# A change to a kernel

A Trainium2 kernel in raw Bass. Each change is traced through the code before it is run; then its result is given, and at the end why.

## The inputs

The reference program's inputs, by name, type and shape:

~~~text
dense_ctx: float32 [512, 16]
ids: int32 [512, 39]
tbl_0: float32 [125000, 16]
tbl_1: float32 [125000, 16]
tbl_2: float32 [1250, 16]
tbl_3: float32 [1250, 16]
tbl_4: float32 [12500, 16]
tbl_5: float32 [1000, 16]
tbl_6: float32 [1250, 16]
tbl_7: float32 [125000, 16]
tbl_8: float32 [1000, 16]
tbl_9: float32 [1000, 16]
tbl_10: float32 [1000, 16]
tbl_11: float32 [1250, 16]
tbl_12: float32 [1250, 16]
tbl_13: float32 [1250, 16]
tbl_14: float32 [1250, 16]
tbl_15: float32 [1250, 16]
tbl_16: float32 [12500, 16]
tbl_17: float32 [1000, 16]
tbl_18: float32 [12500, 16]
tbl_19: float32 [1000, 16]
tbl_20: float32 [1250, 16]
tbl_21: float32 [125000, 16]
tbl_22: float32 [125000, 16]
tbl_23: float32 [125000, 16]
tbl_24: float32 [1250, 16]
tbl_25: float32 [125000, 16]
tbl_26: float32 [125000, 16]
tbl_27: float32 [1000, 16]
tbl_28: float32 [125000, 16]
tbl_29: float32 [12500, 16]
tbl_30: float32 [12500, 16]
tbl_31: float32 [1000, 16]
tbl_32: float32 [1250, 16]
tbl_33: float32 [12500, 16]
tbl_34: float32 [12500, 16]
tbl_35: float32 [125000, 16]
tbl_36: float32 [1250, 16]
tbl_37: float32 [125000, 16]
tbl_38: float32 [1250, 16]
W_top1: float32 [400, 512]
b_top1: float32 [512]
W_top2: float32 [512, 256]
b_top2: float32 [256]
W_top3: float32 [256, 1]
L0_rec_W0: float32 [128, 1521]
L0_rec_b0: float32 [128]
L0_rec_W1: float32 [128, 4992]
L0_rec_b1: float32 [128]
L0_rec_W2: float32 [128, 4992]
L0_rec_b2: float32 [128]
~~~

## The kernel

This version passes the check below. Parts that the changes do not touch are left out, as marked.

~~~python
from contextlib import ExitStack
import concourse.bass as bass
from concourse import mybir
F32 = mybir.dt.float32
F32R = mybir.dt.float32r
I32 = mybir.dt.int32
ALU = mybir.AluOpType
ACT = mybir.ActivationFunctionType
AX = mybir.AxisListType
P = 128
BATCH, FIELDS, DIM, HID = 512, 39, 16, 128
CTX = 16
TOP1, TOP2 = 512, 256
TILE_B = P // DIM
TILES = 4
GROUP_B = TILE_B * TILES
GROUP_N = P * TILES
GROUPS = BATCH // GROUP_B
NT = GROUPS * TILES
QUARTERS = P // GROUP_B
PER_Q = -(-FIELDS // QUARTERS)
SHORT_Q = FIELDS - PER_Q * (QUARTERS - 1)
COLS = QUARTERS * PER_Q
REPS, CHUNKS = 3, 7
ROWS = REPS * FIELDS
LAST_ROWS = 2 * FIELDS
HALF = (FIELDS - 1) // 2
BANK_F = 4
BANKS = -(-FIELDS // BANK_F)
LAST_F = FIELDS - BANK_F * (BANKS - 1)
GRAM = FIELDS + 1
ACT_BANKS = (1, 2, 4, 5, 7, 8, 9)
DVE_BANKS = (0, 3, 6)
N_ACT, N_DVE = len(ACT_BANKS), len(DVE_BANKS)
ACT_RING, DVE_RING = 4, 2
RING = ACT_RING + DVE_RING
N_ACC = 2
BEGINS = DVE_BANKS[0:N_ACC]
PARTS = N_ACC * BANK_F + 1
DVE_ORDER = (("sum before", 8), ("scale", 0), ("sum before", 9), ("scale", 3), ("sum", 1), ("sum", 2),
             ("sum", 4), ("fold before", 0), ("scale", 6), ("sum", 5), ("sum", 7), ("sum", 6))
SUM_ORDER = (1, 2, 4, 5, 7, 6, 8, 9)
N_SUM = len(SUM_ORDER)
GRAM_AT = 3
GRAM_COPY_AT = 4
GATHERS_OF_TILE = (2, 4, 4, 0)
LAYER0_SLOTS = ((0, 4), (0, 9), (1, 4), (1, 8), (2, 4), (2, 9), (3, 4))
HIGH_SLOT = (3, 4)
FIRST_LAYER0_SLOTS = ((1, 8), (2, 0), (2, 2), (2, 5), (2, 8), (3, 1), (3, 4))
FIRST_DIMS_SLOT, FIRST_THREE_SLOT = (0, 9), (2, 3)
NEXT_TURN_SLOT, NEXT_COPY_SLOT = (0, 0), (0, 0)
NEXT_DIMS = 3
# ... lines 53 to 55 left out
LOW_AT = 4
Z0_AT = 6
DIMS_SLOT = (0, 2)
THREE_SLOT = (2, 0)
TURN_SLOT = (2, 6)
COPY_SLOT = (2, 7)
WARM = 24
DIMS_TURN = 7
EARLY = 4
PLAIN = 8
SPLIT_RING = 4
CTX_AT = (0, 32, 64)
CTX_ROWS = CTX_AT[2] + CTX
H1_AT, H2_AT = 0, TOP1 // P
CTX_TURN_SLOT, CTX_COPY_SLOT = (1, 1), (1, 2)
def fields_of(m):
    return BANK_F if m < BANKS - 1 else LAST_F
def tower(nc, dense_ctx, ids, table, bases, W_top1, b_top1, W_top2, b_top2, W_top3,
          W0, b0, W1, b1, W2, b2, out):
    ctx = ExitStack()
    with ctx:
        def sb(name, shape, dt=F32):
            return ctx.enter_context(nc.sbuf_tensor(name, shape, dt))
        def pb(name):
            return ctx.enter_context(nc.psum_tensor(name, [P, 512], F32))
        def sem(name):
            return ctx.enter_context(nc.semaphore(name))
# ... lines 83 to 86 left out
        idx = [sb(f"idx{u}", [P, PER_Q], I32) for u in range(2)]
        emb = [sb(f"emb{u}", [P, PER_Q, DIM]) for u in range(2)]
        embq = [sb(f"embq{u}", [P, DIM, PER_Q]) for u in range(2)]
        embt = sb("embt", [2 * GROUP_B, DIM, COLS])
        x0t = [sb(f"x0t{u}", [P, TILES, COLS]) for u in range(2)]
        x0a = sb("x0a", [P, TILES, COLS])
        x0t3 = sb("x0t3", [P, TILES, ROWS])
        x0r = sb("x0r", [ROWS, GROUP_N])
        late = sb("late", [P, CHUNKS * GROUP_N])
        x1h = [sb(f"x1h{u}", [P, GROUP_N], F32R) for u in range(2)]
        x1l = [sb(f"x1l{u}", [P, GROUP_N], F32R) for u in range(2)]
        w0t = sb("w0t", [ROWS, CHUNKS, HID])
        w1h = sb("w1h", [P, FIELDS * HID], F32R)
        w1l = sb("w1l", [P, FIELDS * HID], F32R)
        w2t = sb("w2t", [P, FIELDS, HID])
        b1c = sb("b1c", [P, HID])
        acc = [sb(f"acc{u}", [P, HID, PARTS]) for u in range(2)]
        x2 = [sb(f"x2_{u}", [P, HID]) for u in range(2)]
        bdiag = [sb(f"bdiag{u}", [P, TILE_B, GRAM]) for u in range(2)]
        spare = [sb(f"spare{i}", [P, BATCH], F32R) for i in range(8)]
        ctx_w = sb("ctx_w", [CTX_ROWS, TOP1], F32R)
        ctx_x = sb("ctx_x", [CTX_ROWS, BATCH], F32R)
        gram = sb("gram", [P, GRAM, BATCH])
        z0raw = sb("z0raw", [P, BATCH])
        b0c = sb("b0c", [P, 1])
        b2c = sb("b2c", [P, 1])
        b0s = sb("b0s", [P, 1])
        b2s = sb("b2s", [P, 1])
        wt3 = sb("wt3", [P, TOP2 // P])
        bt1 = sb("bt1", [P, TOP1 // P])
        bt2 = sb("bt2", [P, TOP2 // P])
        dctx = sb("dctx", [P, BATCH // P, CTX_ROWS])
        yrow = x0r[0:1, :]
        flat = gram[:, :, :].rearrange("p c b -> p (c b)")
        w1raw = flat[:, 0:FIELDS * HID]
        w0raw = flat[:, 10240:10240 + FIELDS * FIELDS]
        w0sym = flat[:, 12288:12288 + CHUNKS * ROWS]
        pairs = late[0:ROWS, :].rearrange("p (c n) -> p c n", c=CHUNKS)
        wt1 = late[:, 0:3 * TOP1].rearrange("p (c n) -> p c n", c=3)
        wt2 = late[:, 3 * TOP1:3 * TOP1 + TOP1 // P * TOP2].rearrange("p (c n) -> p c n", n=TOP2)
        wt1c = late[0:CTX_ROWS, 5 * GROUP_N:6 * GROUP_N]
        wt1h, wt1l = spare[0:3], spare[3:6]
        z1_at, z2_at = (slice(k * BATCH, (k + 1) * BATCH) for k in range(SPLIT_RING - 2, SPLIT_RING))
        zh = [spare[6][:, :], w1h[:, z1_at], w1h[:, z2_at]]
        zl = [spare[7][:, :], w1l[:, z1_at], w1l[:, z2_at]]
        h1 = [gram[:, H1_AT + c, :] for c in range(TOP1 // P)]
        h2 = [gram[:, H2_AT + c, :] for c in range(TOP2 // P)]
        shifted = [flat[:, 13312 + i * TILES * ROWS:13312 + (i + 1) * TILES * ROWS].rearrange("p (t r) -> p t r", t=TILES)
                   for i in range(4)]
        w2h, w2l = w1h, w1l
        gram_h = [b[:, :] for b in x1h] + [w1h[:, i * BATCH:(i + 1) * BATCH] for i in range(SPLIT_RING - 2)]
        gram_l = [b[:, :] for b in x1l] + [w1l[:, i * BATCH:(i + 1) * BATCH] for i in range(SPLIT_RING - 2)]
        x0d = nc.dram_tensor("x0_scratch", [2, 2 * FIELDS, GROUP_N], F32, kind="Internal").ap()
        yb = [pb(f"yb{i}") for i in range(RING)]
        ya, yd = yb[0:ACT_RING], yb[ACT_RING:RING]
        p0 = pb("p0")
        pq = pb("pq")
        ids_in = sem("ids_in")
        ids_rest = sem("ids_rest")
        idx_ready = sem("idx_ready")
        gathered = [sem(f"gathered{u}") for u in range(2)]
        embq_ready = sem("embq_ready")
        embt_in = sem("embt_in")
        w0_in = sem("w0_in")
        w1_in = sem("w1_in")
        w2_in = [sem(f"w2_in{h}") for h in range(len(W2_PIECES) - 1)]
        w2_turned = sem("w2_turned")
        w2_back = sem("w2_back")
        shifted_ready = sem("shifted_ready")
        shifted_turned = sem("shifted_turned")
        small_in = sem("small_in")
        b1_in = sem("b1_in")
        dense_in = sem("dense_in")
        consts = sem("consts")
        w0_sym = sem("w0_sym")
        w_turned = sem("w_turned")
        w_hi = sem("w_hi")
        w_lo = sem("w_lo")
        sp_waited = sem("sp_waited")
        x0a_in = sem("x0a_in")
        x0t_in = [sem(f"x0t_in{u}") for u in range(2)]
        x0t3_ready = sem("x0t3_ready")
        x0_turned = sem("x0_turned")
        x0r_ready = sem("x0r_ready")
        x0d_out = sem("x0d_out")
        rolled_in = [sem(f"rolled_in{h}") for h in range(2)]
        pairs_ready = sem("pairs_ready")
        l0_done = sem("l0_done")
        x1h_ready = sem("x1h_ready")
        x1l_ready = sem("x1l_ready")
        z0_ready = sem("z0_ready")
        bank_ready = sem("bank_ready")
        act_scaled = sem("act_scaled")
        dve_scaled = sem("dve_scaled")
        summed = sem("summed")
        x2_ready = sem("x2_ready")
        bdiag_ready = sem("bdiag_ready")
        gram_done = sem("gram_done")
        gram_copied = sem("gram_copied")
        w2_high = sem("w2_high")
        w2_low = sem("w2_low")
        gram_high = sem("gram_high")
        gram_low = sem("gram_low")
        gram_used = sem("gram_used")
        z2_done = sem("z2_done")
        late_clear = sem("late_clear")
        dense_split = sem("dense_split")
        ctx_in = sem("ctx_in")
        ctx_turned = sem("ctx_turned")
        ctx_high = sem("ctx_high")
        ctx_low = sem("ctx_low")
        z0_biased = sem("z0_biased")
        z_high = sem("z_high")
        z_low = sem("z_low")
        z2_low = sem("z2_low")
        bias_ready = sem("bias_ready")
        h1_done = sem("h1_done")
        h1_ready = sem("h1_ready")
        h2_done = sem("h2_done")
        h2_ready = sem("h2_ready")
        y_done = sem("y_done")
        y_ready = sem("y_ready")
        y_out = sem("y_out")
        def y_bank(t, m):
            if m in ACT_BANKS:
                return ya[(t * N_ACT + ACT_BANKS.index(m)) % ACT_RING]
            return yd[(t * N_DVE + DVE_BANKS.index(m)) % DVE_RING]
        def sums_by(T, m):
            return T * N_SUM + SUM_ORDER.index(m) + 1
        def at_least(T, n):
            return not isinstance(T, int) or T >= n
        W_BANKS = -(-FIELDS // 4)
        W0_BANKS = -(-CHUNKS // 4)
        TURNS = W0_BANKS + W_BANKS + W2_FIRST
        def w2_columns(b0, b1):
            return slice(4 * b0 * HID, min(4 * b1, FIELDS) * HID)
        def w2_piece(b):
            return sum(b >= cut for cut in W2_PIECES[1:])
        def w2_before(T, m):
            return sum(slot < (T, m) for slot in W2_SLOTS)
        def split_weights(b):
            j = PLAIN + 4 * b
            return j * HID, min(j + 4, FIELDS) * HID
        W2_SPLITS = -(-(FIELDS - PLAIN) // 4)
        w2flat = w2t[:, :, :].rearrange("p j h -> p (j h)")
        def samples(eng, g, u, quarters):
            for h in quarters:
                eng.dma_start(embt[u * GROUP_B:(u + 1) * GROUP_B, :, h * PER_Q:(h + 1) * PER_Q],
                              embq[u][h * GROUP_B:(h + 1) * GROUP_B, :, :]).then_inc(embt_in, 16)
        def columns(eng, dst, u, done, tiles):
            for t in tiles:
                b = u * GROUP_B + t * TILE_B
                eng.dma_start(dst[:, t, :], embt[b:b + TILE_B, :, :]).then_inc(done, 16)
        block = ctx.enter_context(nc.Block())
        @block.sync
        def _(sp):
            sp.dma_start(ids_all[:, 0, :], ids[:, 0, :]).then_inc(ids_in, 16)
            sp.dma_start(ids_all[:, 1:GROUPS, :], ids[:, 1:GROUPS, :]).then_inc(ids_rest, 16)
            sp.dma_start(w0raw, W0).then_inc(w0_in, 16)
            sp.dma_start(w1raw, W1).then_inc(w1_in, 16)
            w = w2_columns(W2_PIECES[0], W2_PIECES[1])
            sp.dma_start(w2flat[:, w], W2[:, w]).then_inc(w2_in[0], 16)
            with nc.allow_non_contiguous_dma(reason="a few bias columns"):
                sp.dma_start(wt3[:, :], W_top3.rearrange("(c p) n -> p (c n)", p=P)).then_inc(small_in, 16)
                sp.dma_start(bt1[:, :], b_top1.rearrange("(c p) -> p c", p=P)).then_inc(small_in, 16)
                sp.dma_start(bt2[:, :], b_top2.rearrange("(c p) -> p c", p=P)).then_inc(small_in, 16)
            def store_fields(g, u):
                sp.wait_ge(x0r_ready, g + 1)
                sp.dma_start(x0d[u, :, :], x0r[0:2 * FIELDS, :]).then_inc(x0d_out, 16)
            def load_rolled(g, u):
                sp.wait_ge(x0d_out, g * 16)
                for h, (c0, c1) in enumerate(((0, EARLY), (EARLY, CHUNKS))):
                    if h == 1 and at_least(g, 1):
                        sp.wait_ge(l0_done, g)
                    for q in range(REPS):
                        n = c1 - c0 - (1 if q == REPS - 1 and c1 == CHUNKS else 0)
                        first = x0d[u, c0 + CHUNKS * q:c0 + CHUNKS * q + FIELDS, :]
                        row = first.ap[0][0]
                        src = bass.AP(first.tensor, first.offset, [[row, FIELDS], [row, n], [1, GROUP_N]])
                        sp.dma_start(pairs[q * FIELDS:(q + 1) * FIELDS, c0:c0 + n, :], src).then_inc(rolled_in[h], 16)
            def early_columns(g, u):
                if at_least(g, 1):
                    sp.wait_ge(x0t3_ready, g)
                    sp.sem_inc(sp_waited, 1)
                sp.wait_ge(embt_in, (g + 1) * (16 * QUARTERS))
                columns(sp, x0a, u, x0a_in, range(TILES))
            def load_w2(h):
                w = w2_columns(W2_PIECES[h], W2_PIECES[h + 1])
                sp.dma_start(w2flat[:, w], W2[:, w]).then_inc(w2_in[h], 16)
            def prepare(g, u):
                sp.wait_ge(embq_ready, g + 1)
                samples(sp, g, u, range(QUARTERS))
                early_columns(g, u)
                if isinstance(g, int) and g == 2:
                    load_w2(1)
                store_fields(g, u)
                load_rolled(g, u)
            def period(g, u, more=2):
                if more > 0:
                    if at_least(g, 1):
                        sp.wait_ge(act_scaled, g * (TILES * N_ACT))
                        sp.sem_inc(sp_waited, 1)
                        sp.wait_ge(dve_scaled, g * (TILES * N_DVE))
                        sp.sem_inc(sp_waited, 1)
                        sp.wait_ge(bdiag_ready, g * TILES)
                    columns(sp, x0t[1 - u], 1 - u, x0t_in[1 - u], range(TILES))
                if more > 1:
                    prepare(g + 2, u)
# ... lines 295 to 316 left out
            for at in CTX_AT:
                sp.dma_start(wt1c[at:at + CTX, :], W_top1[3 * P:3 * P + CTX, :]).then_inc(dense_in, 16)
            sp.dma_start(wt2, W_top2.rearrange("(c p) n -> p c n", p=P)).then_inc(dense_in, 16)
            sp.wait_ge(y_ready, 1)
            sp.dma_start(out.rearrange("b n -> n b"), yrow).then_inc(y_out, 16)
            sp.wait_ge(y_out, 16)
        @block.gpsimd
        def _(pool):
            def rows_of(g, u):
                pool.tensor_tensor(idx[u][:, 0:SHORT_Q], ids_all[:, g, 0:SHORT_Q] if isinstance(g, int) else
                                   ids_all[:, bass.ds(g, 1), 0:SHORT_Q].rearrange("p g i -> p (g i)"),
                                   base[:, 0:SHORT_Q], ALU.add).then_inc(idx_ready, 1)
                n = (QUARTERS - 1) * GROUP_B
                pool.tensor_tensor(idx[u][0:n, SHORT_Q:PER_Q], ids_all[0:n, g, SHORT_Q:PER_Q] if isinstance(g, int) else
                                   ids_all[0:n, bass.ds(g, 1), SHORT_Q:PER_Q].rearrange("p g i -> p (g i)"),
                                   base[0:n, SHORT_Q:PER_Q], ALU.add).then_inc(idx_ready, 1)
            def gather(u, i):
                n = P if i < SHORT_Q else (QUARTERS - 1) * GROUP_B
                pool.indirect_dma_start(emb[u][0:n, i, :], None, table[:, :],
                                        bass.IndirectOffsetOnAxis(idx[u][0:n, i:i + 1], 0)).then_inc(gathered[u], 16)
# ... lines 337 to 371 left out
            def spread(g, t, u):
                T = g * TILES + t
                if t == 0:
                    pool.wait_ge(x0t_in[u], (g + 2 - u) * (8 * TILES))
                if at_least(T, 2):
                    pool.wait_ge(gram_done, T - 1)
                pool.tensor_tensor(bdiag[t % 2][:, :, 0:FIELDS],
                                   mask[:, :, None].to_broadcast([P, TILE_B, FIELDS]),
                                   x0t[u][:, t, None, 0:FIELDS].to_broadcast([P, TILE_B, FIELDS]),
                                   ALU.mult).then_inc(bdiag_ready, 1)
            def pair_chunk(g, c):
                rows = ROWS if c < CHUNKS - 1 else LAST_ROWS
                if c == 0:
                    pool.wait_ge(x0r_ready, g + 1)
                if c in (0, EARLY):
                    pool.wait_ge(rolled_in[c // EARLY], g * (16 * REPS))
                pool.tensor_tensor(pairs[0:rows, c, :], pairs[0:rows, c, :], x0r[0:rows, :],
                                   ALU.mult).then_inc(pairs_ready, 1)
# ... lines 390 to 398 left out
                        if todo:
                            gather(1 - u, todo.pop(0))
                    if t == 0 and after > 0:
                        for c in range(EARLY, CHUNKS):
                            pair_chunk(g + 1, c)
                    if t == TILES - 1 and after > 1:
                        for c in range(EARLY):
                            pair_chunk(g + 2, c)
            for c in range(EARLY):
                pair_chunk(1, c)
            period(0, 0, 3)
            with pool.Fori(0, GROUPS // 2 - 2) as it:
                period(it * 2 + 1, 1, 3)
                period(it * 2 + 2, 0, 3)
            period(GROUPS - 3, 1, 2)
            period(GROUPS - 2, 0, 1)
            pool.wait_ge(l0_done, GROUPS)
            pool.memset(wt1c, 0.0).then_inc(late_clear, 1)
            def split_dense(t):
                if t == 0:
                    pool.wait_ge(dense_in, 16 * 5)
                    for c in range(3):
                        pool.tensor_copy(wt1h[c][:, :], wt1[:, c, :]).then_inc(dense_split, 1)
                if t == 1:
                    pool.wait_ge(dense_split, 3)
                    for c in range(3):
                        pool.tensor_tensor(wt1l[c][:, :], wt1[:, c, :], wt1h[c][:, :].bitcast(F32),
                                           ALU.subtract).then_inc(dense_split, 1)
                if t == 2:
                    low = slice(CTX_AT[2], CTX_AT[2] + CTX)
                    pool.wait_ge(late_clear, 1)
                    pool.tensor_copy(ctx_w[:, :], wt1c).then_inc(dense_split, 1)
                    pool.wait_ge(dense_split, 7)
                    pool.tensor_tensor(ctx_w[low, :], wt1c[low, :], ctx_w[low, :].bitcast(F32), ALU.subtract).then_inc(dense_split, 1)
                    pool.wait_ge(dense_split, 8)
            for t in range(TILES):
                spread(GROUPS - 1, t, 1)
                split_dense(t)
            pool.wait_ge(z_high, 1)
            pool.tensor_tensor(zl[0], z0raw[:, :], zh[0].bitcast(F32), ALU.subtract).then_inc(z_low, 1)
            for b in range(W2_SPLITS):
                lo, hi = split_weights(b)
                pool.wait_ge(w2_high, b + 1)
                pool.tensor_tensor(w2l[:, lo:hi], w2flat[:, lo:hi], w2h[:, lo:hi].bitcast(F32),
                                   ALU.subtract).then_inc(w2_low, 1)
            pool.wait_ge(z_high, 2)
            pool.tensor_tensor(zl[1], gram[:, FIELDS, :], zh[1].bitcast(F32), ALU.subtract).then_inc(z_low, 1)
        @block.scalar
        def _(act):
            act.dma_start(base[:, :], bases).then_inc(ids_in, 16)
            act.wait_ge(ids_in, 16 * 2)
            with nc.allow_non_contiguous_dma(reason="a few bias columns"):
                act.dma_start(b0c[:, :], b0.rearrange("(p n) -> p n", n=1)).then_inc(small_in, 16)
                act.dma_start(b2c[:, :], b2.rearrange("(p n) -> p n", n=1)).then_inc(small_in, 16)
            act.dma_start(b1c[:, :], b1.rearrange("(a h) -> a h", a=1).to_broadcast([P, HID])).then_inc(b1_in, 16)
            def copy_weights(n):
                act.wait_ge(w_turned, n + 1)
                if n < W0_BANKS:
                    for i in range(4 * n, min(4 * n + 4, CHUNKS)):
                        rows = ROWS if i < CHUNKS - 1 else LAST_ROWS
                        op = act.activation(w0t[0:rows, i, :], yb[n % RING][0:rows, (i % 4) * HID:(i % 4 + 1) * HID], ACT.Copy)
                    op.then_inc(w_hi, 1)
                else:
                    j = 4 * (n - W0_BANKS)
                    w = min(4, FIELDS - j) * HID
                    act.activation(w1h[:, j * HID:j * HID + w], yb[n % RING][:, 0:w], ACT.Copy).then_inc(w_hi, 1)
            def copy_fields(g):
                act.wait_ge(x0_turned, g + 1)
                if at_least(g, 1):
                    act.wait_ge(pairs_ready, g * CHUNKS)
                act.activation(x0r[:, :], pq[0:ROWS, :], ACT.Copy).then_inc(x0r_ready, 1)
            def dims_outside(g, half_g, u):
                act.wait_ge(gathered[u], (half_g + 1) * (16 * PER_Q))
                if at_least(g, 2):
                    act.wait_ge(embt_in, (g - 1) * (16 * QUARTERS))
                act.activation(embq[u][:, :, :], emb[u][:, :, :].rearrange("p i d -> p d i"),
                               ACT.Copy).then_inc(embq_ready, 1)
            def three_times(g):
                act.wait_ge(x0a_in, (g + 1) * (16 * TILES))
                if at_least(g, 1):
                    act.wait_ge(x0_turned, g)
                act.activation(x0t3[:, :, :].rearrange("p t (r j) -> p t r j", r=REPS),
                               x0a[:, :, None, 0:FIELDS].to_broadcast([P, TILES, REPS, FIELDS]),
                               ACT.Copy).then_inc(x0t3_ready, 1)
            def shift_fields(c):
                reps = REPS if c < CHUNKS - 1 else REPS - 1
                first = x0t3[:, :, c:c + FIELDS]
                rows, tiles, cols = first.ap
                if c == 0:
                    act.wait_ge(x0t3_ready, 1)
                if c >= len(shifted):
                    act.wait_ge(shifted_turned, c - len(shifted) + 1)
                act.activation(shifted[c % len(shifted)][:, :, 0:reps * FIELDS].rearrange("p t (r j) -> p t r j", r=reps),
                               bass.AP(first.tensor, first.offset, [rows, tiles, [CHUNKS, reps], cols]),
                               ACT.Copy).then_inc(shifted_ready, 1)
            def copy_w2(b):
                w = w2_columns(b, b + 1)
                act.wait_ge(w2_turned, b - W2_FIRST + 1)
                act.activation(w2flat[:, w], pq[:, 0:w.stop - w.start], ACT.Copy).then_inc(w2_back, 1)
            def high_part(g, u):
                act.wait_ge(l0_done, g + 1)
                if at_least(g, 2):
                    act.wait_ge(bank_ready, (g - 1) * (TILES * BANKS))
                act.activation(x1h[u][:, :], p0[:, :], ACT.Identity, bias=b0c[:, :]).then_inc(x1h_ready, 1)
            def copy_gram(T):
                act.wait_ge(gram_done, T + 1)
                act.activation(gram[:, :, bass.ds(T * TILE_B, TILE_B)],
                               pq[:, 0:TILE_B * GRAM].rearrange("p (b c) -> p c b", c=GRAM),
                               ACT.Copy).then_inc(gram_copied, 1)
            def scale(g, t, u, m):
                T = g * TILES + t
                if t == 0 and m == ACT_BANKS[0]:
                    act.wait_ge(x0t_in[u], (g + 2 - u) * (8 * TILES))
                act.wait_ge(bank_ready, T * BANKS + m + 1)
                y = y_bank(t, m)
                for i in range(fields_of(m)):
                    j = BANK_F * m + i
                    part = y[:, i * HID:(i + 1) * HID]
                    op = act.activation(part, part, ACT.Copy, scale=x0t[u][:, t, j:j + 1])
                op.then_inc(act_scaled, 1)
            def period(g, half_g, u, more):
                for t in range(TILES):
                    T = g * TILES + t
                    for m in range(BANKS):
# ... lines 523 to 541 left out
                        if more == 0 and (t, m) == THREE_SLOT:
                            act.wait_ge(z0_ready, GROUPS)
                            act.activation(z0raw[:, :], z0raw[:, :], ACT.Identity, bias=b0s[:, :]).then_inc(z0_biased, 1)
                        if more == 0 and (t, m) == COPY_SLOT:
                            act.wait_ge(z0_biased, 1)
# ... lines 547 to 560 left out
            shift_fields(0)
            copy_fields(0)
            for c in range(1, CHUNKS):
                shift_fields(c)
                if c == NEXT_DIMS:
                    dims_outside(1, 0, 1)
            act.wait_ge(small_in, 16 * 5)
            act.activation(b0s[:, :], b0c[:, :], ACT.Copy, scale=float(DIM)).then_inc(bias_ready, 1)
            act.activation(b2s[:, :], b2c[:, :], ACT.Copy, scale=float(DIM)).then_inc(bias_ready, 1)
            act.wait_ge(b1_in, 16)
            for u in range(2):
                act.activation(acc[u][:, :, PARTS - 1], b1c[:, :], ACT.Copy).then_inc(bias_ready, 1)
            high_part(0, 0)
            three_times(1)
            period(0, 0, 0, 2)
            period(1, 0, 1, 2)
            for it in range(1, GROUPS // 2 - 1):
                period(it * 2, it, 0, 2)
                period(it * 2 + 1, it, 1, 2)
            period(GROUPS - 2, GROUPS // 2 - 1, 0, 1)
            period(GROUPS - 1, GROUPS // 2 - 1, 1, 0)
            def w2_high_part(b):
                lo, hi = split_weights(b)
                if b == 0:
                    act.wait_ge(bank_ready, NT * BANKS)
                act.activation(w2h[:, lo:hi], w2flat[:, lo:hi], ACT.Copy).then_inc(w2_high, 1)
            def gram_high_part(i):
                r = i % SPLIT_RING
                if i == 0:
                    act.wait_ge(gram_copied, NT)
                if i >= SPLIT_RING:
                    act.wait_ge(gram_used, i - SPLIT_RING + 1)
                act.activation(gram_h[r], gram[:, PLAIN + i, :], ACT.Copy).then_inc(gram_high, 1)
            copy_gram(NT - 2)
            for b in range(W2_SPLITS // 2):
                w2_high_part(b)
            copy_gram(NT - 1)
            for i in range(FIELDS - PLAIN):
                gram_high_part(i)
                if 1 <= i <= W2_SPLITS - W2_SPLITS // 2:
                    w2_high_part(W2_SPLITS // 2 + i - 1)
                if i == 2 * SPLIT_RING:
                    act.activation(zh[1], gram[:, FIELDS, :], ACT.Copy).then_inc(z_high, 1)
            act.wait_ge(z2_done, 1)
            act.activation(zh[2], p0[:, :], ACT.Identity, bias=b2s[:, :]).then_inc(z_high, 1)
            for c in range(TOP1 // P):
                act.wait_ge(h1_done, c + 1)
                act.activation(h1[c], yb[c][:, :], ACT.Relu, bias=bt1[:, c:c + 1]).then_inc(h1_ready, 1)
            for c in range(TOP2 // P):
                act.wait_ge(h2_done, c + 1)
                act.activation(h2[c], yd[c][:, :], ACT.Relu, bias=bt2[:, c:c + 1]).then_inc(h2_ready, 1)
            act.wait_ge(y_done, 1)
            act.activation(yrow, p0[0:1, :], ACT.Copy).then_inc(y_ready, 1)
        @block.vector
        def _(dve):
            dve.wait_ge(w0_in, 16)
            step = FIELDS + 1
            def cut(at, n):
                return w0raw[:, at:at + step * (n - 1) + 1:step]
            for s in range(HALF + 1):
                at = (s % CHUNKS) * ROWS + (s // CHUNKS) * FIELDS
                n = FIELDS - s
                if s == 0:
                    dve.tensor_copy(w0sym[:, at:at + FIELDS], cut(0, FIELDS)).then_inc(w0_sym, 1)
                else:
                    dve.tensor_tensor(w0sym[:, at:at + n], cut(s, n), cut(FIELDS * s, n), ALU.add).then_inc(w0_sym, 1)
                    dve.tensor_tensor(w0sym[:, at + n:at + FIELDS], cut(step * n + s - FIELDS, s),
                                      cut(step * n + FIELDS * (s - FIELDS), s), ALU.add).then_inc(w0_sym, 1)
            def low_weights(n):
                j = 4 * ((n - W0_BANKS) % W_BANKS)
                w = min(4, FIELDS - j) * HID
                dve.wait_ge(w_turned, n + 1)
                if n >= W0_BANKS + W_BANKS:
                    dve.tensor_copy(w2flat[:, j * HID:j * HID + w], yb[n % RING][:, 0:w]).then_inc(w_lo, 1)
                    return
                dve.wait_ge(w_hi, n + 1)
                dve.tensor_tensor(w1l[:, j * HID:j * HID + w], yb[n % RING][:, 0:w],
                                  w1h[:, j * HID:j * HID + w].bitcast(F32), ALU.subtract).then_inc(w_lo, 1)
            def low_part(g, u):
                dve.wait_ge(x1h_ready, g + 1)
                dve.scalar_tensor_tensor(out=x1l[u][:, :], in0=p0[:, :], scalar=b0c[:, :],
                                         in1=x1h[u][:, :].bitcast(F32), op0=ALU.add,
                                         op1=ALU.subtract).then_inc(x1l_ready, 1)
            def sum_dims(g):
                dve.wait_ge(l0_done, g + 1)
                dve.tensor_reduce(z0raw[:, bass.ds(g * GROUP_B, GROUP_B)],
                                  p0[:, :].rearrange("p (b d) -> p b d", d=DIM), AX.X,
                                  ALU.add).then_inc(z0_ready, 1)
            def parts(y, n):
                return y[:, 0:n * HID].rearrange("p (j h) -> p h j", h=HID)
            def scale(g, t, u, m):
                T = g * TILES + t
                if t == 0 and m == DVE_BANKS[0]:
                    dve.wait_ge(x0t_in[u], (g + 2 - u) * (8 * TILES))
                dve.wait_ge(bank_ready, T * BANKS + m + 1)
# ... lines 656 to 667 left out
            def add_bank(T, t, m):
# ... lines 669 to 679 left out
                part = acc[t % 2][:, :, at:at + n]
                dve.tensor_tensor(part, part, parts(y_bank(t, m), n), ALU.add).then_inc(summed, 1)
            def fold(T, t):
                dve.wait_ge(summed, (T + 1) * N_SUM)
                if at_least(T, 2):
                    dve.wait_ge(gram_done, T - 1)
                dve.tensor_reduce(x2[t % 2][:, :], acc[t % 2][:, :, :], AX.X, ALU.add).then_inc(x2_ready, 1)
            def period(g, u, more):
                for t in range(TILES):
                    T = g * TILES + t
                    for kind, m in DVE_ORDER:
# ... lines 691 to 693 left out
                            add_bank(T, t, m)
                        elif at_least(T, 1):
                            if kind == "sum before":
                                add_bank(T - 1, (t + TILES - 1) % TILES, m)
                            else:
                                fold(T - 1, (t + TILES - 1) % TILES)
                        if more and t == TILES - 1 and (kind, m) == ("sum", LOW_AT):
                            low_part(g + 1, 1 - u)
                        if more and t == TILES - 1 and (kind, m) == ("sum", Z0_AT):
                            sum_dims(g + 1)
                        if not more and t == 1 and (kind, m) == ("sum", LOW_AT):
                            low = slice(CTX_AT[1], CTX_AT[1] + CTX)
                            dve.wait_ge(ctx_high, 1)
                            dve.tensor_tensor(ctx_x[low, :], p0[low, :], ctx_x[low, :].bitcast(F32),
                                              ALU.subtract).then_inc(ctx_low, 1)
            for n in range(W0_BANKS, TURNS):
                low_weights(n)
            dve.wait_ge(x0r_ready, 1)
            for c in range(CHUNKS):
                rows = ROWS if c < CHUNKS - 1 else LAST_ROWS
                dve.wait_ge(shifted_turned, c + 1)
                dve.tensor_tensor(pairs[0:rows, c, :], yb[(TURNS + c) % RING][0:rows, :], x0r[0:rows, :],
                                  ALU.mult).then_inc(pairs_ready, 1)
            low_part(0, 0)
            sum_dims(0)
            dve.wait_ge(bias_ready, 4)
            period(0, 0, True)
            period(1, 1, True)
            with dve.Fori(1, GROUPS // 2 - 1) as it:
                period(it * 2, 0, True)
                period(it * 2 + 1, 1, True)
            period(GROUPS - 2, 0, True)
            period(GROUPS - 1, 1, False)
            for kind, m in DVE_ORDER:
                if kind == "sum before":
                    add_bank(NT - 1, TILES - 1, m)
            fold(NT - 1, TILES - 1)
            for i in range(FIELDS - PLAIN):
                r = i % SPLIT_RING
                if i >= SPLIT_RING:
                    dve.wait_ge(gram_used, i - SPLIT_RING + 1)
                dve.wait_ge(gram_high, i + 1)
                dve.tensor_tensor(gram_l[r], gram[:, PLAIN + i, :], gram_h[r].bitcast(F32),
                                  ALU.subtract).then_inc(gram_low, 1)
            dve.wait_ge(z_high, 3)
            dve.scalar_tensor_tensor(out=zl[2], in0=p0[:, :], scalar=b2s[:, :], in1=zh[2].bitcast(F32),
                                     op0=ALU.add, op1=ALU.subtract).then_inc(z2_low, 1)
        @block.tensor
        def _(pe):
            pe.wait_ge(consts, 9)
            pe.wait_ge(w0_sym, 2 * HALF + 1)
            def wait_bank(n):
                if n < W0_BANKS + RING:
                    if n >= RING:
                        pe.wait_ge(w_hi, n - RING + 1)
                else:
                    pe.wait_ge(w_lo, n - RING - W0_BANKS + 1)
            def turn_weights(n):
                if n >= RING:
                    wait_bank(n)
                if n == W0_BANKS:
                    pe.wait_ge(w1_in, 16)
                if n == W0_BANKS + W_BANKS:
                    pe.wait_ge(w2_in[0], 16)
                if n < W0_BANKS:
                    for i in range(4 * n, min(4 * n + 4, CHUNKS)):
                        rows = ROWS if i < CHUNKS - 1 else LAST_ROWS
                        op = pe.transpose(yb[n % RING][0:rows, (i % 4) * HID:(i % 4 + 1) * HID],
                                          w0sym[:, i * ROWS:i * ROWS + rows], ident[:, :])
                else:
                    raw = w1raw if n < W0_BANKS + W_BANKS else w2flat
                    j0 = 4 * ((n - W0_BANKS) % W_BANKS)
                    for j in range(j0, min(j0 + 4, FIELDS)):
                        op = pe.transpose(yb[n % RING][:, (j - j0) * HID:(j - j0 + 1) * HID],
                                          raw[:, j * HID:(j + 1) * HID], ident[:, :])
                op.then_inc(w_turned, 1)
            def turn_fields(g):
                pe.wait_ge(x0t3_ready, g + 1)
                if at_least(g, 1):
                    pe.wait_ge(x0r_ready, g)
                if at_least(g, 2):
                    pe.wait_ge(gram_copied, (g - 1) * TILES - 3)
                if isinstance(g, int) and g in (2, 3) and w2_before((g - 2) * TILES + TURN_SLOT[0], TURN_SLOT[1]):
                    pe.wait_ge(w2_back, w2_before((g - 2) * TILES + TURN_SLOT[0], TURN_SLOT[1]))
                for t in range(TILES):
                    op = pe.transpose(pq[0:ROWS, t * P:(t + 1) * P], x0t3[:, t, :], ident[:, :])
                op.then_inc(x0_turned, 1)
            def turn_shifted(c):
                rows = ROWS if c < CHUNKS - 1 else LAST_ROWS
                y = yb[(TURNS + c) % RING]
                pe.wait_ge(shifted_ready, c + 1)
                if c < RING:
                    pe.wait_ge(w_lo, TURNS + c - RING - W0_BANKS + 1)
                else:
                    pe.wait_ge(pairs_ready, c - RING + 1)
                for t in range(TILES):
                    op = pe.transpose(y[0:rows, t * P:(t + 1) * P], shifted[c % len(shifted)][:, t, 0:rows], ident[:, :])
                op.then_inc(shifted_turned, 1)
            def turn_w2(T, m, b):
                pe.wait_ge(w2_in[w2_piece(b)], 16)
                pe.wait_ge(gram_copied, T - 1 if m >= GRAM_AT else T - 2)
                pe.wait_ge(x0r_ready, 2 + sum((k, TURN_SLOT) < (T // TILES, (T % TILES, m)) for k in range(2)))
                if b > W2_FIRST:
                    pe.wait_ge(w2_back, b - W2_FIRST)
                for j in range(4 * b, min(4 * b + 4, FIELDS)):
                    op = pe.transpose(pq[:, (j % 4) * HID:(j % 4 + 1) * HID], w2t[:, j, :], ident[:, :])
                op.then_inc(w2_turned, 1)
            def layer0(g, c):
                if c == 0 and at_least(g, 1):
                    pe.wait_ge(x1h_ready, g)
                    pe.wait_ge(x1l_ready, g)
                    pe.wait_ge(z0_ready, g)
                rows = ROWS if c < CHUNKS - 1 else LAST_ROWS
                pe.wait_ge(pairs_ready, g * CHUNKS + c + 1)
                op = pe.matmul(p0[:, :], w0t[0:rows, c, :], pairs[0:rows, c, :],
                               start=(c == 0), stop=(c == CHUNKS - 1))
                if c == CHUNKS - 1:
                    op.then_inc(l0_done, 1)
            def gram_product(T, p, turned):
                pe.wait_ge(x2_ready, T + 1)
                pe.wait_ge(bdiag_ready, T + 1)
                if at_least(T, 1):
                    pe.wait_ge(gram_copied, T)
                pe.wait_ge(x0r_ready, turned)
                pe.matmul(pq[:, 0:TILE_B * GRAM], x2[p][:, :], bdiag[p][:, :, :].rearrange("p b c -> p (b c)"),
                          start=True, stop=True).then_inc(gram_done, 1)
            def bank_free(T, m):
                if m in BEGINS:
                    pe.wait_ge(dve_scaled, T * N_DVE + BEGINS.index(m) + 1)
                else:
                    pe.wait_ge(summed, sums_by(T, m))
            def layer1_bank(g, t, u, m, low=None):
                T = g * TILES + t
# ... lines 827 to 834 left out
                at = BANK_F * m * HID
                cols = slice(t * P, (t + 1) * P)
                hi, lo = x1h[u][:, cols], x1l[u][:, cols]
                pe.matmul(y[:, 0:w], hi, w1h[:, at:at + w], start=True, stop=False)
                pe.matmul(y[:, 0:w], hi, w1l[:, at:at + w], start=False, stop=False)
                if low is not None:
                    pe.wait_ge(x1l_ready, low)
                pe.matmul(y[:, 0:w], lo, w1h[:, at:at + w], start=False,
                          stop=True).then_inc(bank_ready, 1)
            def period(g, u, more):
                pe.wait_ge(x1h_ready, g + 1)
                for t in range(TILES):
                    T = g * TILES + t
                    for m in range(BANKS):
# ... lines 849 to 855 left out
                        if (t, m) == CTX_TURN_SLOT and more == 0:
                            pe.wait_ge(ctx_in, 16 * 3)
                            pe.wait_ge(z0_ready, GROUPS)
                            for c in range(BATCH // P):
                                op = pe.transpose(p0[0:CTX_ROWS, c * P:(c + 1) * P], dctx[:, c, :], ident[:, :])
                            op.then_inc(ctx_turned, 1)
# ... lines 862 to 891 left out
            def layer2_plain(h):
                cols = slice(h * BATCH // 2, (h + 1) * BATCH // 2)
                for j in range(PLAIN):
                    pe.matmul(p0[:, cols], w2t[:, j, :], gram[:, j, cols], start=(h == 0 and j == 0), stop=False)
            pe.wait_ge(ctx_low, 1)
            pe.wait_ge(gram_copied, NT // 2)
            layer2_plain(0)
            def first_terms(c):
                cols = slice(c * P, (c + 1) * P)
                pe.matmul(yb[c][:, :], wt1h[0][:, cols], zh[0], start=True, stop=False)
                pe.matmul(yb[c][:, :], wt1l[0][:, cols], zh[0], start=False, stop=False)
                pe.matmul(yb[c][:, :], wt1h[0][:, cols], zl[0], start=False, stop=False)
                pe.matmul(yb[c][:, :], ctx_w[:, cols], ctx_x[:, :], start=False, stop=False)
            pe.wait_ge(z_high, 1)
            pe.wait_ge(z_low, 1)
            pe.wait_ge(dense_split, 8)
            pe.wait_ge(summed, NT * N_SUM)
            first_terms(0)
            gram_product(NT - 1, 1, GROUPS)
            for c in range(1, TOP1 // P):
                first_terms(c)
            pe.wait_ge(gram_copied, NT)
            layer2_plain(1)
            for i in range(FIELDS - PLAIN):
                r, j = i % SPLIT_RING, PLAIN + i
                w = slice(j * HID, (j + 1) * HID)
                pe.wait_ge(w2_high, i // 4 + 1)
                pe.wait_ge(gram_high, i + 1)
                pe.matmul(p0[:, :], w2h[:, w], gram_h[r], start=False, stop=False)
                pe.wait_ge(w2_low, i // 4 + 1)
                pe.matmul(p0[:, :], w2l[:, w], gram_h[r], start=False, stop=False)
                pe.wait_ge(gram_low, i + 1)
                op = pe.matmul(p0[:, :], w2h[:, w], gram_l[r], start=False, stop=(j == FIELDS - 1))
                op.then_inc(z2_done if j == FIELDS - 1 else gram_used, 1)
            pe.wait_ge(z_high, 2)
            pe.wait_ge(z_low, 2)
            for c in range(TOP1 // P):
                cols = slice(c * P, (c + 1) * P)
                pe.matmul(yb[c][:, :], wt1h[1][:, cols], zh[1], start=False, stop=False)
                pe.matmul(yb[c][:, :], wt1l[1][:, cols], zh[1], start=False, stop=False)
                pe.matmul(yb[c][:, :], wt1h[1][:, cols], zl[1], start=False, stop=False)
            pe.wait_ge(z_high, 3)
            for c in range(TOP1 // P):
                cols = slice(c * P, (c + 1) * P)
                pe.matmul(yb[c][:, :], wt1h[2][:, cols], zh[2], start=False, stop=False)
                pe.matmul(yb[c][:, :], wt1l[2][:, cols], zh[2], start=False, stop=False)
            pe.wait_ge(z2_low, 1)
            pe.wait_ge(dense_in, 16 * 5)
            for c in range(TOP1 // P):
                pe.matmul(yb[c][:, :], wt1h[2][:, c * P:(c + 1) * P], zl[2], start=False,
                          stop=True).then_inc(h1_done, 1)
            for c in range(TOP1 // P):
                pe.wait_ge(h1_ready, c + 1)
                for o in range(TOP2 // P):
                    op = pe.matmul(yd[o][:, :], wt2[:, c, o * P:(o + 1) * P], h1[c],
                                   start=(c == 0), stop=(c == TOP1 // P - 1))
                    if c == TOP1 // P - 1:
                        op.then_inc(h2_done, 1)
            for c in range(TOP2 // P):
                pe.wait_ge(h2_ready, c + 1)
                op = pe.matmul(p0[0:1, :], wt3[:, c:c + 1], h2[c], start=(c == 0), stop=(c == TOP2 // P - 1))
            op.then_inc(y_done, 1)
_REST = ["W_top1", "b_top1", "W_top2", "b_top2", "W_top3", "L0_rec_W0", "L0_rec_b0",
         "L0_rec_W1", "L0_rec_b1", "L0_rec_W2", "L0_rec_b2"]
def kernel(**inputs):
    import numpy as _np
    import concourse.bacc as _bacc
    from concourse import mybir as _mybir
    from concourse.bass_utils import run_bass_kernel_spmd as _run
    nc = _bacc.Bacc("TRN2", target_bir_lowering=False, num_devices=1,
                     dynamic_dma_scratch_size=8192)
    arrays, aps = {}, {}
    tables = [_np.asarray(inputs[f"tbl_{j}"]) for j in range(FIELDS)]
    begins = [0]
    for t in tables[:-1]:
        begins.append(begins[-1] + t.shape[0])
    begins += [0] * (COLS - FIELDS)
    laid = {"table": _np.concatenate(tables, axis=0),
            "bases": _np.repeat(_np.array(begins, _np.int32).reshape(QUARTERS, PER_Q), GROUP_B, axis=0)}
    given = _np.asarray(inputs["ids"])
    ids = _np.zeros((BATCH, COLS), given.dtype)
    ids[:, :FIELDS] = given
    laid["ids"] = ids.reshape(GROUPS, GROUP_B, QUARTERS, PER_Q).transpose(2, 1, 0, 3).reshape(P, GROUPS, PER_Q)
    for name in ["dense_ctx", "ids", "table", "bases"] + _REST:
        a = _np.ascontiguousarray(laid[name] if name in laid else inputs[name])
        arrays[f"in_{name}_dram"] = a
        aps[name] = nc.dram_tensor(f"in_{name}_dram", a.shape, _mybir.dt.from_np(a.dtype),
                                   kind="ExternalInput").ap()
    out = nc.dram_tensor("out_0_dram", (BATCH, 1), _mybir.dt.float32, kind="ExternalOutput").ap()
    tower(nc, aps["dense_ctx"], aps["ids"], aps["table"], aps["bases"], *[aps[n] for n in _REST], out)
    r = _run(nc, [arrays], core_ids=[0])
    return r.results[0]["out_0_dram"]
~~~

## The check

Each version is built for the chip and then run in the instruction-level simulator with its race detector on. The run must end, and the outputs must be finite and agree with the reference within bounds. A version can fail by a data race, a semaphore race, a deadlock, NaN or inf, wrong values, a read of memory that it has not written, or a refusal by the build. The simulator fills memory that was never written with NaN and refuses most reads of bytes that still belong to an earlier tile.

## Change 1, to the kernel above

~~~diff
--- before.py
+++ after.py
@@ -131,6 +131,11 @@
         zl = [spare[7][:, :], w1l[:, z1_at], w1l[:, z2_at]]
         h1 = [gram[:, H1_AT + c, :] for c in range(TOP1 // P)]
         h2 = [gram[:, H2_AT + c, :] for c in range(TOP2 // P)]
+        wt2f = late[:, 3 * TOP1:3 * TOP1 + TOP1 // P * TOP2]
+        WT2_AT, H1_HALF_AT = 16 * HID, 24 * HID
+        wt2_h, wt2_l = (w[:, WT2_AT:WT2_AT + TOP1 // P * TOP2] for w in (w1h, w1l))
+        h1_h, h1_l = ([b[:, :] for b in x] + [w[:, H1_HALF_AT + i * BATCH:H1_HALF_AT + (i + 1) * BATCH] for i in range(2)]
+                      for x, w in ((x1h, w1h), (x1l, w1l)))
         shifted = [flat[:, 13312 + i * TILES * ROWS:13312 + (i + 1) * TILES * ROWS].rearrange("p (t r) -> p t r", t=TILES)
                    for i in range(4)]
         w2h, w2l = w1h, w1l
@@ -201,7 +206,10 @@
         z2_low = sem("z2_low")
         bias_ready = sem("bias_ready")
         h1_done = sem("h1_done")
-        h1_ready = sem("h1_ready")
+        wt2_split = sem("wt2_split")
+        h1_high = sem("h1_high")
+        h1_full = sem("h1_full")
+        h1_low = sem("h1_low")
         h2_done = sem("h2_done")
         h2_ready = sem("h2_ready")
         y_done = sem("y_done")
@@ -443,6 +451,14 @@
                                    ALU.subtract).then_inc(w2_low, 1)
             pool.wait_ge(z_high, 2)
             pool.tensor_tensor(zl[1], gram[:, FIELDS, :], zh[1].bitcast(F32), ALU.subtract).then_inc(z_low, 1)
+            halves = [slice(i * TOP1, (i + 1) * TOP1) for i in range(TOP2 // P)]
+            pool.wait_ge(gram_low, FIELDS - PLAIN)
+            pool.wait_ge(gram_used, 16)
+            for w in halves:
+                pool.tensor_copy(wt2_h[:, w], wt2f[:, w]).then_inc(wt2_split, 1)
+            pool.wait_ge(wt2_split, 2)
+            for w in halves:
+                pool.tensor_tensor(wt2_l[:, w], wt2f[:, w], wt2_h[:, w].bitcast(F32), ALU.subtract).then_inc(wt2_split, 1)
         @block.scalar
         def _(act):
             act.dma_start(base[:, :], bases).then_inc(ids_in, 16)
@@ -605,7 +621,7 @@
             act.activation(zh[2], p0[:, :], ACT.Identity, bias=b2s[:, :]).then_inc(z_high, 1)
             for c in range(TOP1 // P):
                 act.wait_ge(h1_done, c + 1)
-                act.activation(h1[c], yb[c][:, :], ACT.Relu, bias=bt1[:, c:c + 1]).then_inc(h1_ready, 1)
+                act.activation(h1_h[c], yb[c][:, :], ACT.Relu, bias=bt1[:, c:c + 1]).then_inc(h1_high, 1)
             for c in range(TOP2 // P):
                 act.wait_ge(h2_done, c + 1)
                 act.activation(h2[c], yd[c][:, :], ACT.Relu, bias=bt2[:, c:c + 1]).then_inc(h2_ready, 1)
@@ -738,6 +754,12 @@
             dve.wait_ge(z_high, 3)
             dve.scalar_tensor_tensor(out=zl[2], in0=p0[:, :], scalar=b2s[:, :], in1=zh[2].bitcast(F32),
                                      op0=ALU.add, op1=ALU.subtract).then_inc(z2_low, 1)
+            for c in range(TOP1 // P):
+                dve.wait_ge(h1_done, c + 1)
+                dve.tensor_scalar(h1[c], yb[c][:, :], bt1[:, c:c + 1], 0.0, ALU.add, ALU.max).then_inc(h1_full, 1)
+                dve.wait_ge(h1_full, c + 1)
+                dve.wait_ge(h1_high, c + 1)
+                dve.tensor_tensor(h1_l[c], h1[c], h1_h[c].bitcast(F32), ALU.subtract).then_inc(h1_low, 1)
         @block.tensor
         def _(pe):
             pe.wait_ge(consts, 9)
@@ -940,11 +962,18 @@
             for c in range(TOP1 // P):
                 pe.matmul(yb[c][:, :], wt1h[2][:, c * P:(c + 1) * P], zl[2], start=False,
                           stop=True).then_inc(h1_done, 1)
+            pe.wait_ge(wt2_split, 4)
             for c in range(TOP1 // P):
-                pe.wait_ge(h1_ready, c + 1)
+                pe.wait_ge(h1_high, c + 1)
                 for o in range(TOP2 // P):
-                    op = pe.matmul(yd[o][:, :], wt2[:, c, o * P:(o + 1) * P], h1[c],
-                                   start=(c == 0), stop=(c == TOP1 // P - 1))
+                    w = slice(c * TOP2 + o * P, c * TOP2 + (o + 1) * P)
+                    pe.matmul(yd[o][:, :], wt2_h[:, w], h1_h[c], start=(c == 0), stop=False)
+                    pe.matmul(yd[o][:, :], wt2_l[:, w], h1_h[c], start=False, stop=False)
+            for c in range(TOP1 // P):
+                pe.wait_ge(h1_low, c + 1)
+                for o in range(TOP2 // P):
+                    op = pe.matmul(yd[o][:, :], wt2_h[:, c * TOP2 + o * P:c * TOP2 + (o + 1) * P], h1_l[c],
+                                   start=False, stop=(c == TOP1 // P - 1))
                     if c == TOP1 // P - 1:
                         op.then_inc(h2_done, 1)
             for c in range(TOP2 // P):
~~~

### Trace

1. The diff, hunk by hunk.
- Hunk 1 adds views. `wt2f` is `late[:, 1536:2560]`. `wt2_h`/`wt2_l` are `w1h`/`w1l` columns 2048..3071. `h1_h` is `x1h[0]`, `x1h[1]`, `w1h[:, 3072:3584]`, `w1h[:, 3584:4096]`; `h1_l` is the same in `x1l`/`w1l`. No new allocation.
- Hunk 2 drops `h1_ready` and adds `wt2_split`, `h1_high`, `h1_full`, `h1_low`.
- Hunk 3 (GpSimd) waits `gram_low >= 31` and `gram_used >= 16`, copies two 512-column halves into `wt2_h`, waits `wt2_split >= 2`, writes `wt2_l`.
- Hunk 4 (ScalarE) sends the Relu of `yb[c]` to `h1_h[c]` and increments `h1_high`.
- Hunk 5 (VectorE) adds, per c, a `tensor_scalar` reading `yb[c]` into `h1[c]`, then a subtract into `h1_l[c]`.
- Hunk 6 (TensorE) waits `wt2_split >= 4`, runs two matmuls per (c, o) after `h1_high`, then one after `h1_low`, into `yd[o]`.

2. Shapes and indices. `wt2` is the view `p (c n) -> p c n` with n = 256, so `wt2[:, c, o*128:(o+1)*128]` is flat column `c*256 + o*128`. That is the new `w`: 0..127 for (0,0), 384..511 for (1,1), 896..1023 for (3,1). `halves` is 0..511 and 512..1023, which covers all 1024 columns. `w1h` has 39*128 = 4992 columns, so 4096 is in bounds. The removed wait on `h1_ready` is replaced by `h1_high`, and no printed line still names `h1_ready`.

3. Does GpSimd overwrite W2 halves that layer 2 still reads? Columns 2048..3071 hold `w2h`/`w2l` for j = 16..23, that is i = 8..15 with `PLAIN` = 8. `gram_used` is incremented by the third matmul of trips i = 0..29, and trip 30 increments `z2_done`. So `gram_used >= 16` means the last matmul of trip 15 has completed. The Trainium skill, "PSUM — Partial Sum Buffer", states that matmuls start and complete in program order, so all reads for j up to 23 are finished. ScalarE's writes `w2_high_part(2)` and `(3)` cover 2048..3071; TensorE waited `w2_high >= 4` at i = 12, before that increment. `pool.wait_ge(gram_used, 16)` closes it.

4. Is `wt2f` loaded before GpSimd reads it? The printed increments of `dense_in` are three `wt1c` DMAs and the `wt2` DMA; the fifth lies in omitted lines 295 to 316. `split_dense(0)` has `pool.wait_ge(dense_in, 16 * 5)` earlier on the same engine, and 80 is the same total that TensorE waits for before using `wt2`. The read is covered.

5. GpSimd's own read of `wt2_h`. The two copies raise `wt2_split` to 2, and `pool.wait_ge(wt2_split, 2)` stands before the subtracts. Only those copies can have incremented it by then. The subtracts take it to 4, and TensorE waits for 4, the final value. All operands are in SBUF, so GpSimd may touch them. One producer, no ambiguous threshold.

6. Are the `h1_h` and `h1_l` bytes free? `x1h[0:2]` and `x1l[0:2]` are `gram_h[0:2]` and `gram_l[0:2]`, last read by TensorE in trip 29 (r = 1) and trip 28 (r = 0). Columns 3072..4095 hold j = 24..31, trips 16..23. Every `h1_done` increment sits on a matmul issued after trip 30, so it completes after them. VectorE's reads of `gram_h[r]` precede `gram_low`, which TensorE waits for up to 31. ScalarE and VectorE both wait `h1_done >= c + 1` before writing. `zh[1]`, `zh[2]` are columns 0..1023, disjoint from the new views. Nothing is overwritten early.

7. `h1[c]` is `gram[:, c, :]` for c = 0..3, now written by VectorE. Its earlier readers are the `layer2_plain` matmuls, which precede `h1_done`. `h2[c]` is `gram[:, 4 + c, :]`, a different range. `dve.wait_ge(h1_full, c + 1)` orders the same-engine read of `h1[c]`, and `dve.wait_ge(h1_high, c + 1)` orders the read of `h1_h[c]`. VectorE reads `bt1`, loaded under `small_in`; ScalarE waited `small_in >= 80` before incrementing `bias_ready`, and VectorE has `dve.wait_ge(bias_ready, 4)`. The `tensor_scalar` has one PSUM tensor input, one pointer scalar and one immediate, which is legal for VectorE.

8. Do ScalarE and VectorE read bank `yb[c]` together? The lines are:
- ScalarE: `act.wait_ge(h1_done, c + 1)`, then `act.activation(h1_h[c], yb[c][:, :], ...)`.
- VectorE: `dve.wait_ge(h1_done, c + 1)`, then `dve.tensor_scalar(h1[c], yb[c][:, :], ...)`.

Trip c = 0: the matmul on `yb[0]` raises `h1_done` to 1. ScalarE's previous instruction is the `zh[2]` activation, VectorE's is the `zl[2]` op, and both finished before that matmul (`z_high >= 3`, `z2_low >= 1`). Both engines are idle at the same wait and are released by the same increment. Each reads all 128 partitions and all 512 fp32 columns of one bank. The wait on `h1_high` comes after the `tensor_scalar`, so it orders only the subtract. ScalarE waits on nothing that VectorE raises here.

Trip c = 1: VectorE has seen `h1_high >= 1`, which covers ScalarE's read of `yb[0]` only; the read of `yb[1]` is unordered against ScalarE's. Trip c = 3: VectorE has seen `h1_high >= 3`, covering `yb[2]`, not `yb[3]`.

The Trainium skill, "PSUM — Partial Sum Buffer", states that two engines on one bank and quadrant at once raise the collision error, a ScalarE read against a VectorE read included, and that colliding readers mostly get wrong data. The passing code orders such pairs: `low_part` waits `x1h_ready` before reading `p0`, and `low_weights` waits `w_hi`. The new read has no such line, so this is an unordered bank conflict.

9. Accumulation in `yd[o]`. Each `yd[o]` is its own bank. `start=True` falls on the first matmul at c = 0 for each o, all later ones use `start=False`, and `stop` with `h2_done` falls on c = 3 of the low loop, giving 2 increments as ScalarE expects. The terms are high·high, low·high and high·low, the same three as in `first_terms`. TensorE writes `yd` while the other engines read `yb[0:4]`, which are different banks. The flags are sound.

10. Can the new waits hang? `gram_low` reaches 31 from VectorE's loop and `gram_used` reaches 16 from TensorE's. TensorE needs `z_low >= 2` from GpSimd, which is incremented before the new waits. `wt2_split` reaches 4 without anything after TensorE's wait on it. `h1_high`, `h1_full` and `h1_low` each reach 4. No cycle forms. Three more semaphores net is small against the 256 on the core, of which some are reserved.

11. Weighing. The SBUF aliases are closed by `gram_used >= 16` and by `h1_done`, the counts are reachable, and the arithmetic matches the existing split scheme. One fault remains: the ScalarE and VectorE reads of `yb[c]` hang on the same `h1_done` value with nothing between them, on every trip and every schedule, first at c = 0 on `yb[0]`. The omitted parts of `add_bank`, `layer1_bank`, `period` and `scale` precede this phase and do not decide it. The forecast is a data race reported as a PSUM bank conflict at the first top-layer evacuation.

Verdict before the run: it fails with a data race (chance of passing: 10 in 100).

### Result

The version failed with a data race.

~~~text
PsumBankConflict: PSUM bank conflict (core 0): Activation READ(yb0) and the earlier DVE READ(yb0) both use PSUM bank 0, partitions 0-31, and nothing orders them: the earlier instruction is DVE instruction #895 and engine Activation is only synchronized with DVE instructions through #894.
Prior Instruction I-4856 : DVE TensorScalarPtr wait:S[h1_done]>=1 out=[dt.float32@gram_set:[[20480, 128], [1, 512]]] in=[dt.float32@yb0_set:[[512, 128], [1, 512]], dt.float32@bt1_set:[[4, 128], [1, 1]], 0] op0=AluOpType.add reverse0=False op1=AluOpType.max reverse1=False apply_transpose=False is_tensor_scalar_addr=False is_scalar_tensor_tensor=False is_tensor_tensor_scan=False negate_second_output=False  update:S[h1_full]++1
Current Instruction I-3382 : ACT Activation wait:S[h1_done]>=1 out=[dt.float32r@x1h0_set:[[512, 128], [1, 512]]] in=[dt.float32@yb0_set:[[512, 128], [1, 512]], dt.float32@bt1_set:[[4, 128], [1, 1]], 1, 0] func=ActivationFunctionType.Relu  update:S[h1_high]++1
~~~

## Trying a fix

Step 8 found it: Activation I-3382 and DVE I-4856 both read `yb0` at `h1_done >= 1`, with Activation synchronized only through DVE #894, not #895. The repair must order each pair of reads; moving `dve.wait_ge(h1_high, c + 1)` ahead of `tensor_scalar` adds no wait.

~~~diff
--- before.py
+++ after.py
@@ -757,7 +757,7 @@
             for c in range(TOP1 // P):
                 dve.wait_ge(h1_done, c + 1)
+                dve.wait_ge(h1_high, c + 1)
                 dve.tensor_scalar(h1[c], yb[c][:, :], bt1[:, c:c + 1], 0.0, ALU.add, ALU.max).then_inc(h1_full, 1)
                 dve.wait_ge(h1_full, c + 1)
-                dve.wait_ge(h1_high, c + 1)
                 dve.tensor_tensor(h1_l[c], h1[c], h1_h[c].bitcast(F32), ALU.subtract).then_inc(h1_low, 1)
         @block.tensor
~~~

ScalarE raises `h1_high` to c + 1 only when its read of `yb[c]` is complete, so VectorE's read follows it, while ScalarE may go on to the next bank. ScalarE waits only for `h1_done` there, so no cycle arises. All four trips are covered and counts stay unchanged. The remaining risk is a hidden fault in the SBUF aliases of `w1h` and `w1l` or in the split arithmetic; the printed waits appear to close the aliases. Chance of passing: 92 in 100.

The patched version passed the check.

The pass confirms that ordering the two reads of `yb[c]` removes the conflict, and no further fault showed in the simulator; the patched version was not run on a chip. It cures the fault. It gives up the overlap of the two reads of one bank. The kept wait on `h1_done` is implied by the one on `h1_high`. Making ScalarE wait for `h1_full` before the Relu would be another place to mend, with `dve.wait_ge(h1_high, c + 1)` left where change 1 has it; both mends together would deadlock.

## Why change 1 failed

The deciding rule comes from the Trainium skill, "PSUM — Partial Sum Buffer": two engines on one bank and quadrant at once collide, read against read included. In the passing kernel ScalarE was the only reader of `yb[c]` at this point, so `h1_done` was enough.

A chip would be harmed (not run): the same page reports status 1004 and mostly wrong data for colliding readers.

The trace in hindsight. Step 8 decided it, with the right pair, bank and trip. Step 6 has one false detail: `zh[1]` and `zh[2]` are columns 1024..2047 of `w1h` (k = 2 and 3, times 512), not 0..1023, which are `gram_h[2]` and `gram_h[3]`; they are still disjoint from the new views, so its conclusion stands. Step 4 rested on left-out lines for the fifth `dense_in` increment; four are printed. The patched version differs from the failing one only in where VectorE waits for `h1_high`, and the simulator reported nothing against the aliases of steps 3, 5, 6 and 7, the flags of step 9 or the counts of step 10.

To carry over. When a change adds a second engine that reads or writes a PSUM bank which another engine already accesses, check that, where both touch the same 32-partition quadrant, one access is ordered after the completion of the other. A shared wait on the matmul's semaphore orders neither read against the other.
